# A change to a kernel

A Trainium2 kernel in raw Bass. Each change is traced through the code before it is run; then its result is given, and at the end why.

## The inputs

From the reference program:

~~~python
kernel_name = 'mk_vit_tower_postln_d4_tok_img768_r4_233254'
~~~

The reference program's inputs, by name, type and shape:

~~~text
x: float32 [32, 3, 84, 84]
L0_tok_offset_w: float32 [512, 3, 16, 16]
L0_tok_offset_b: float32 [512]
L0_tok_dconv_w: float32 [192, 3, 16, 16]
L0_tok_bn_gamma: float32 [192]
L0_tok_bn_beta: float32 [192]
L0_attn_Wq: float32 [192, 192]
L0_attn_Wkv: float32 [192, 192]
L0_attn_Wo_ctx: float32 [192, 192]
L0_attn_bo_ctx: float32 [192]
L0_attn_Wo_lat: float32 [192, 192]
L0_attn_bo_lat: float32 [192]
L0_attn_ln_g: float32 [16]
L0_attn_ln_b: float32 [16]
L0_ffn_Wg: float32 [192, 8]
L0_ffn_W1: float32 [8, 192, 1024]
L0_ffn_W2: float32 [8, 512, 192]
L1_attn_Wq: float32 [768, 192]
L1_attn_bq: float32 [768]
L1_attn_Wk: float32 [192, 192]
L1_attn_bk: float32 [192]
L1_attn_Wv: float32 [192, 192]
L1_attn_bv: float32 [192]
L1_attn_A: float32 [16, 16]
L1_attn_id_bias: float32 [48, 16]
L1_attn_sink_scalars: float32 [48, 1, 1]
L1_attn_v_nulls: float32 [4, 192]
L1_attn_Wo: float32 [4, 192, 192]
L1_attn_bo: float32 [4, 192]
L1_ffn_Wg: float32 [8, 192]
L1_ffn_bg: float32 [8]
L1_ffn_Wqkv: float32 [576, 192]
L1_ffn_bqkv: float32 [576]
L1_ffn_Wproj: float32 [192, 192]
L1_ffn_bproj: float32 [192]
L1_ffn_A: float32 [8, 16, 192]
L1_ffn_ba: float32 [8, 16]
L1_ffn_Bm: float32 [8, 576, 16]
L1_ffn_bb: float32 [8, 576]
L2_attn_qkv_w: float32 [576, 192]
L2_attn_proj_w: float32 [192, 192]
L2_attn_proj_b: float32 [192]
L2_ffn_gate_weight: float32 [16, 192]
L2_ffn_Wg: float32 [16, 768, 192]
L2_ffn_Wu: float32 [16, 768, 192]
L2_ffn_Wd: float32 [16, 192, 768]
L2_ffn_Ws_g: float32 [384, 192]
L2_ffn_Ws_u: float32 [384, 192]
L2_ffn_Ws_d: float32 [192, 384]
L3_attn_Wq: float32 [192, 192]
L3_attn_bq: float32 [192]
L3_attn_Wk: float32 [192, 192]
L3_attn_bk: float32 [192]
L3_attn_Wv: float32 [192, 192]
L3_attn_bv: float32 [192]
L3_attn_Wp: float32 [192, 192]
L3_attn_bp: float32 [192]
L3_ffn_W_qkv: float32 [576, 192]
L3_ffn_b_qkv: float32 [576]
L3_ffn_W_gate: float32 [8, 192]
L3_ffn_b_gate: float32 [8]
L3_ffn_A: float32 [8, 16, 192]
L3_ffn_B_lora: float32 [8, 576, 16]
L3_ffn_W_proj: float32 [192, 192]
L3_ffn_b_proj: float32 [192]
~~~

## The kernel

This version passes the check below. Parts that the changes do not touch are left out, as marked.

~~~python
from contextlib import ExitStack, contextmanager
import numpy as np
import concourse.bass as bass
from concourse import mybir
F32 = mybir.dt.float32
U32 = mybir.dt.uint32
TO_INTEGER = 1.5 * 2 ** 23
ALU = mybir.AluOpType
ACT = mybir.ActivationFunctionType
AX_X = mybir.AxisListType.X
IMAGES, TOKENS, DIM = 32, 25, 192
HEADS, HEAD_DIM = 12, 16
QUAD = 32
IMG_PER_TILE = 4
P = QUAD * IMG_PER_TILE
TILES = IMAGES // IMG_PER_TILE
HALVES = 2
HALF = DIM // HALVES
GROUPS = HEADS // 4
# ... lines 20 to 22 left out
class Tower:
# ... lines 24 to 37 left out
    def sb(self, name, shape):
        return self.scope.enter_context(self.nc.sbuf_tensor(self.prefix + name, shape, F32))
# ... lines 40 to 75 left out
def finish_norm(tw, name):
# ... lines 77 to 79 left out
    with nc.Block() as block:
# ... lines 81 to 90 left out
        def _(act):
            act.wait_ge(aggregated, TILES)
            nc.scalar.activation(tw.rstd[:], tw.mean_var[:, :, 1:2], ACT.Sqrt, bias=tw.eps[:]).then_inc(rooted, 1)
def rope_attention(tw, name, w, fetch):
    nc = tw.nc
    PAIRS = TILES // 2
    IMAGES_2 = 2 * IMG_PER_TILE
    PAIR_TOKENS = IMAGES_2 * TOKENS
# ... lines 99 to 101 left out
    FIRST_Q, FIRST_K, LAST = 0, 1, 2
    scale = HEAD_DIM ** -0.5
    half = P // 2
    folded, scaled_out, ones_ready = tw.sem(name + "_folded"), tw.sem(name + "_scaled_out"), tw.sem(name + "_ones")
    tokens_cleared, ends_cleared, probs_cleared, out_cleared = (tw.sem(name + x) for x in ("_tokens_cleared", "_ends_cleared", "_probs_cleared", "_out_cleared"))
    hT_in_psum, hT_ready = tw.sem(name + "_hT_in_psum"), tw.sem(name + "_hT_ready")
    in_psum, turned, rotated = ([tw.sem(f"{name}_{x}{b}") for b in range(3)] for x in ("in_psum", "turned", "rotated"))
    last_q_rotated, k_wide, k_ready = tw.sem(name + "_last_q_rotated"), tw.sem(name + "_k_wide"), tw.sem(name + "_k_ready")
    v_in_psum, v_squared, v_summed, v_logged, v_inverse, v_spread, v_ready = (tw.sem(name + x) for x in ("_v_in_psum", "_v_squared", "_v_summed", "_v_logged", "_v_inverse", "_v_spread", "_v_ready"))
    scores_in_psum, masked, row_max, shifted, probs_ready = (tw.sem(name + x) for x in ("_scores_in_psum", "_masked", "_row_max", "_shifted", "_probs"))
    pT_in_psum, pT_ready = tw.sem(name + "_pT_in_psum"), tw.sem(name + "_pT_ready")
    out_in_psum, inv_ready, out_ready = tw.sem(name + "_out_in_psum"), tw.sem(name + "_inv_ready"), tw.sem(name + "_out_ready")
    outT_in_psum, outT_ready = tw.sem(name + "_outT_in_psum"), tw.sem(name + "_outT_ready")
    y_in_psum, y_ready = tw.sem(name + "_y_in_psum"), tw.sem(name + "_y_ready")
    with ExitStack() as ctx:
        def sb(nm, shape):
            return ctx.enter_context(nc.sbuf_tensor(name + nm, shape, F32))
        def pb(nm, shape):
            return ctx.enter_context(nc.psum_tensor(name + nm, shape, F32))
        hT = sb("hT", [P, 2, HALVES, 2, P])
        parts = sb("parts", [P, 2, 3, 2, PAIR_TOKENS])
        kr = sb("kr", [P, 2, 2, IMAGES_2, QUAD])
        qT = sb("qT", [P, 2, 2, IMAGES_2, QUAD])
        kd = sb("kd", [P, 2, 2, IMAGES_2, 4, QUAD])
        v_square = sb("v_square", [P, IMG_PER_TILE * GROUPS * HEAD_DIM])
        v_rstd = sb("v_rstd", [P, 2, IMG_PER_TILE * GROUPS])
        v_rstd_wide = sb("v_rstd_wide", [P, 2, IMG_PER_TILE * GROUPS, 4])
        v_heads = sb("v_heads", [P, 4, IMG_PER_TILE, GROUPS, 4, HEAD_DIM + 1])
        probs = sb("probs", [P, 2, GROUPS, 4, QUAD])
        pT = sb("pT", [P, 2, GROUPS, P])
        top = sb("top", [P, 2, HEADS])
# ... lines 133 to 149 stand in the diff
        block.sync(fetch)
        @block.tensor
        def _(pe):
            def turn_tokens(t):
# ... lines 154 to 160 stand in the diff
            def project(f, b):
# ... lines 162 to 171 stand in the diff
                        mm = nc.tensor.matmul(bank_of[b][:, turn * PAIR_TOKENS:(turn + 1) * PAIR_TOKENS], w["qk"][:, k, b, turn, :], tokens,
                                              start=(k == 0), stop=(k == 1))
                mm.then_inc(in_psum[b], 1)
            def project_values(t):
# ... lines 176 to 188 stand in the diff
            def score(t):
                f, z = t // 2, t % 2
                pe.wait_ge(rotated[FIRST_Q], f + 1)
                pe.wait_ge(k_wide, f + 1)
# ... lines 193 to 204 stand in the diff
                pe.wait_ge(probs_ready, t + 1)
                if t >= 2:
                    pe.wait_ge(outT_ready, t - 1)
                for g in range(GROUPS):
                    mm = nc.tensor.transpose(bank_t[:, g * P:(g + 1) * P], probs[:, t % 2, g].rearrange("p a n -> p (a n)"), tw.identity[:])
                mm.then_inc(pT_in_psum, 1)
# ... lines 211 to 218 stand in the diff
                        mm = nc.tensor.matmul(bank_o[at, g * WIDE:(g + 1) * WIDE], pT[:, t % 2, g, at], v_heads[:, t % 4, j, g, :, :], start=True, stop=True)
                mm.then_inc(out_in_psum, 1)
            def turn_out(t):
                pe.wait_ge(out_ready, t + 1)
                pe.wait_ge(pT_ready, min(t + 2, TILES))
                if t:
                    pe.wait_ge(outT_ready, t)
                for k in range(HALVES):
                    mm = nc.tensor.transpose(ps_outT[:, k * P:(k + 1) * P], out[:, t % 2, k * HALF:(k + 1) * HALF], tw.identity[:])
# ... lines 228 to 234 stand in the diff
                    pe.wait_ge(scaled_out, 2)
                for c in range(2):
                    for k in range(HALVES):
                        mm = nc.tensor.matmul(ps_y, outT[:, t % 2, c, k].rearrange("q j n -> q (j n)"), w["proj"][:, c, k, :],
                                              start=(c == 0 and k == 0), stop=(c == 1 and k == 1))
# ... lines 240 to 249 stand in the diff
                if 0 <= i < TILES:
                    score(i)
                if 1 <= i <= TILES:
# ... lines 253 to 269 stand in the diff
        def _(dve):
            nc.vector.memset(hT[HALF:P], 0.0).then_inc(tokens_cleared, 1)
            nc.vector.memset(qT[:, :, :, :, TOKENS:QUAD], 0.0)
            nc.vector.memset(kd[:, :, :, :, :, TOKENS:QUAD].rearrange("p z b i a n -> p (z b i a) n"), 0.0).then_inc(ends_cleared, 1)
            sums = v_heads[:, :, :, :, :, HEAD_DIM].rearrange("p t j g a -> p (t j g) a")
            nc.vector.tensor_copy(sums, w["row_head"][:].unsqueeze(1).to_broadcast([P, 4 * IMG_PER_TILE * GROUPS, 4]))
# ... lines 276 to 279 left out
            def turn(f, b):
                dve.wait_ge(in_psum[b], f + 1)
                if f >= 2:
                    dve.wait_ge(rotated[b], f - 1)
# ... lines 284 to 297 stand in the diff
                    dve.wait_ge(v_ready, t - 1)
                nc.vector.tensor_reduce(v_rstd[:, t % 2, :], v_square[:].rearrange("p (x d) -> p x d", d=HEAD_DIM), AX_X, ALU.add).then_inc(v_summed, 1)
            def store_values(t):
                dve.wait_ge(v_inverse, t + 1)
                columns = IMG_PER_TILE * GROUPS
                nc.vector.tensor_tensor(v_rstd_wide[:, t % 2], v_rstd[:, t % 2, :].unsqueeze(2).to_broadcast([P, columns, 4]),
                                        w["row_head"][:].unsqueeze(1).to_broadcast([P, columns, 4]), ALU.mult).then_inc(v_spread, 1)
                dve.wait_ge(v_spread, t + 1)
# ... lines 306 to 312 stand in the diff
                dve.wait_ge(probs_cleared, 1)
                by_group = top[:, t % 2].rearrange("p (g a) -> p g a", g=GROUPS)
                shape = [P, GROUPS, 4, TOKENS]
                if t >= 2:
                    dve.wait_ge(pT_in_psum, t - 1)
                x = probs[:, t % 2, :, :, 0:TOKENS]
                nc.vector.tensor_tensor(x, ps_s, w["mask"][:].unsqueeze(1).unsqueeze(1).to_broadcast(shape), ALU.add).then_inc(masked, 1)
                dve.wait_ge(masked, t + 1)
                nc.vector.tensor_reduce(by_group, x, AX_X, ALU.max).then_inc(row_max, 1)
                dve.wait_ge(row_max, t + 1)
                nc.vector.tensor_tensor(x, x, by_group.unsqueeze(3).to_broadcast(shape), ALU.subtract).then_inc(shifted, 1)
            def divide(t):
                dve.wait_ge(out_in_psum, t + 1)
                nc.vector.reciprocal(inv_sum[:, t % 2].unsqueeze(2), ps_o[:, :, HEAD_DIM:HEAD_DIM + 1]).then_inc(inv_ready, 1)
                dve.wait_ge(inv_ready, t + 1)
                if t >= 2:
                    dve.wait_ge(outT_in_psum, t - 1)
                nc.vector.tensor_tensor(out[:, t % 2].rearrange("p (h d) -> p h d", d=HEAD_DIM), ps_o[:, :, 0:HEAD_DIM],
                                        inv_sum[:, t % 2].unsqueeze(2).to_broadcast([P, HEADS, HEAD_DIM]), ALU.mult).then_inc(out_ready, 1)
            def add_residual(t):
                dve.wait_ge(y_in_psum, t + 1)
# ... lines 334 to 363 stand in the diff
        def _(act):
            def store_tokens(t):
# ... lines 366 to 379 stand in the diff
                act.wait_ge(v_logged, t + 1)
                nc.scalar.activation(v_rstd[:, t % 2, :], v_rstd[:, t % 2, :], ACT.Exp, scale=-0.5).then_inc(v_inverse, 1)
            def exponent(t):
                act.wait_ge(shifted, t + 1)
                x = probs[:, t % 2, :, :, 0:TOKENS].rearrange("p g a n -> p (g a) n")
                nc.scalar.activation(x, x, ACT.Exp, scale=scale).then_inc(probs_ready, 1)
            def store_probs(t):
# ... lines 387 to 389 left out
                nc.scalar.copy(pT[:, t % 2].rearrange("p g n -> p (g n)"), bank_t[:, 0:GROUPS * P]).then_inc(pT_ready, 1)
# ... lines 391 to 401 left out
            for i in range(-2, TILES + 2):
                f, z = i // 2 + 1, i % 2
                if 0 <= i < TILES:
                    square_values(i)
# ... lines 406 to 413 stand in the diff
                    store_tokens(2 * f + 2 + z)
        @block.gpsimd
        def _(pool):
            nc.gpsimd.memset(outT[:], 0.0).then_inc(out_cleared, 1)
            nc.gpsimd.memset(probs[:, :, :, :, TOKENS:QUAD].rearrange("p z g a n -> p (z g a) n"), 0.0).then_inc(probs_cleared, 1)
            def add(rows, to, f, b):
                p = parts[rows, f % 2, b]
                return nc.gpsimd.tensor_tensor(to[rows, f % 2, b // 2, :, 0:TOKENS], by_image(p[:, 0, :]), by_image(p[:, 1, :]), ALU.add)
            everything, low, high = slice(0, P), slice(0, half), slice(half, P)
            for f in range(PAIRS):
# ... lines 424 to 445 stand in the diff
    PAIR_TOKENS = 2 * IMG_PER_TILE * TOKENS
    WIDE = 4 * (HEAD_DIM + 1)
    scale = HEAD_DIM ** -0.5
    adapted, unit = kind == "adapted", kind == "unit"
# ... lines 450 to 455 left out
    q_ready, k_first, k_scaled, k_ready, k_wide = (tw.sem(name + x) for x in ("_q_ready", "_k_first", "_k_scaled", "_k_ready", "_k_wide"))
    v_in_psum, v_act, v_dve = tw.sem(name + "_v_in_psum"), tw.sem(name + "_v_act"), tw.sem(name + "_v_dve")
    scores_in_psum, row_max, shifted, probs_ready = (tw.sem(name + x) for x in ("_scores_in_psum", "_row_max", "_shifted", "_probs"))
    pT_in_psum, pT_ready = tw.sem(name + "_pT_in_psum"), tw.sem(name + "_pT_ready")
    out_in_psum, inv_ready, out_ready = tw.sem(name + "_out_in_psum"), tw.sem(name + "_inv_ready"), tw.sem(name + "_out_ready")
    outT_in_psum, outT_ready = tw.sem(name + "_outT_in_psum"), tw.sem(name + "_outT_ready")
    y_in_psum, y_ready = tw.sem(name + "_y_in_psum"), tw.sem(name + "_y_ready")
    with ExitStack() as ctx:
        def sb(nm, shape):
            return ctx.enter_context(nc.sbuf_tensor(name + nm, shape, F32))
        def pb(nm, shape):
            return ctx.enter_context(nc.psum_tensor(name + nm, shape, F32))
# ... lines 468 to 477 left out
        qT = sb("qT", [P, 2, 2, 2 * IMG_PER_TILE, QUAD])
        kd = sb("kd", [P, 2, 2, 2 * IMG_PER_TILE, 4, TOKENS])
        v_heads = sb("v_heads", [P, 4, IMG_PER_TILE, GROUPS, 4, HEAD_DIM + 1])
# ... lines 481 to 486 left out
        bank_h, bank_a, bank_b = pb("bank_h", [P, 512]), pb("bank_a", [P, 512]), pb("bank_b", [P, 512])
        bank_s, bank_t, bank_o = pb("bank_s", [P, GROUPS, 512]), pb("bank_t", [P, 512]), pb("bank_o", [P, 512])
        ps_v = bank_h[:, 0:IMG_PER_TILE * GROUPS * (HEAD_DIM + 1)].rearrange("p (x d) -> p x d", d=HEAD_DIM + 1)
        ps_s = bank_s[:, :, 0:4 * TOKENS].rearrange("p g (a n) -> p g a n", n=TOKENS)
        ps_o = bank_o[:, 0:GROUPS * WIDE].rearrange("p (h d) -> p h d", d=HEAD_DIM + 1)
        ps_outT = bank_t[0:HALF, 0:HALVES * P]
        ps_y = bank_o[:, 0:DIM]
        half = P // 2
        ps_q = (bank_a[:, 0:PAIR_TOKENS], bank_a[0:half, PAIR_TOKENS:2 * PAIR_TOKENS])
        ps_k = (bank_b[:, 0:PAIR_TOKENS], bank_a[half:P, PAIR_TOKENS:2 * PAIR_TOKENS])
        ps_down = bank_b[:, PAIR_TOKENS:2 * PAIR_TOKENS]
# ... lines 498 to 502 left out
        def image_tokens(t, k, j):
            at = slice(QUAD * j, QUAD * (j + 1))
            return given.hT[0:ROWS[k], k, t, at] if adapted else hT[0:ROWS[k], t // 2 % 2, k, t % 2, at]
# ... lines 506 to 509 left out
        def _(pe):
            def turn_tokens(f):
                pe.wait_ge(normed, 2 * f + 2)
                if f:
                    pe.wait_ge(v_act, 2 * f)
                    pe.wait_ge(v_dve, 2 * f)
                for k in range(HALVES):
                    for z in range(2):
                        mm = nc.tensor.transpose(bank_h[0:HALF, (2 * k + z) * P:(2 * k + z + 1) * P], h[:, 2 * f + z, k * HALF:(k + 1) * HALF], tw.identity[:])
                mm.then_inc(hT_in_psum, 1)
# ... lines 520 to 526 left out
            def project(f, ps, at):
                for k in range(HALVES):
                    mm = nc.tensor.matmul(ps, w["qk"][0:ROWS[k], k, at:at + P], pair_tokens(f, k), start=(k == 0), stop=(k == 1 and not adapted))
                if adapted:
                    mm = nc.tensor.matmul(ps, w["up_qk"][:, at:at + P], mixT[:, f % 2, :, 0:TOKENS], start=False, stop=True)
                return mm
            def project_queries_keys(f):
# ... lines 534 to 541 left out
                project(f, bank_b[:, 0:PAIR_TOKENS], P).then_inc(b_in_psum, 1)
                if f:
                    pe.wait_ge(q_ready, f)
                    pe.wait_ge(k_ready, f)
                project(f, bank_a[:, 0:PAIR_TOKENS], 0)
                project(f, bank_a[:, PAIR_TOKENS:2 * PAIR_TOKENS], 2 * P).then_inc(a_in_psum, 1)
            def sum_squares(f):
# ... lines 549 to 551 left out
                for x in range(2):
                    nc.tensor.matmul(bank_h[:, x * PAIR_TOKENS:(x + 1) * PAIR_TOKENS], w["same_head"][:], square[:, f % 2, x, :], start=True, stop=True)
                nc.tensor.matmul(bank_b[:, PAIR_TOKENS:2 * PAIR_TOKENS], w["same_head"][:], square[:, f % 2, 2, :], start=True, stop=True).then_inc(sums_in_psum, 1)
            def project_values(t):
# ... lines 556 to 564 left out
                for j in range(IMG_PER_TILE):
                    for k in range(HALVES):
                        for a in range(4):
                            mm = nc.tensor.matmul(ps_v[QUAD * a:QUAD * (a + 1), GROUPS * j:GROUPS * (j + 1), :], image_tokens(t, k, j), w["v"][0:ROWS[k], k, a, :],
                                                  start=(k == 0), stop=(k == 1 and not adapted))
                    if adapted:
                        for a in range(4):
                            mm = nc.tensor.matmul(ps_v[QUAD * a:QUAD * (a + 1), GROUPS * j:GROUPS * (j + 1), :], mixT[:, t // 2 % 2, t % 2 * IMG_PER_TILE + j, :],
                                                  w["up_v"][:, a, :], start=False, stop=True)
                mm.then_inc(v_in_psum, 1)
            def score(t):
                f, z = t // 2, t % 2
                pe.wait_ge(q_ready, f + 1)
                pe.wait_ge(k_ready, f + 1)
# ... lines 579 to 582 left out
                for g in range(GROUPS):
                    rows = slice(half, P) if g == 1 else slice(0, half)
                    for j in range(IMG_PER_TILE):
                        mm = nc.tensor.matmul(bank_s[QUAD * j:QUAD * (j + 1), g, 0:4 * TOKENS], qT[rows, f % 2, g // 2, z * IMG_PER_TILE + j, :],
                                              kd[rows, f % 2, g // 2, z * IMG_PER_TILE + j, :, :], start=True, stop=True)
                mm.then_inc(scores_in_psum, 1)
# ... lines 589 to 595 left out
            def mix_values(t):
# ... lines 597 to 599 left out
                if t >= 2:
                    pe.wait_ge(y_ready, t - 1)
                for g in range(GROUPS):
                    for j in range(IMG_PER_TILE):
                        at = slice(QUAD * j, QUAD * (j + 1))
                        mm = nc.tensor.matmul(bank_o[at, g * WIDE:(g + 1) * WIDE], pT[:, t % 2, g, at], v_heads[:, t % 4, j, g, :, :], start=True, stop=True)
                mm.then_inc(out_in_psum, 1)
            def turn_out(t):
                pe.wait_ge(out_ready, t + 1)
# ... lines 609 to 614 left out
            def project_out(t):
                pe.wait_ge(outT_ready, t + 1)
                pe.wait_ge(out_ready, min(t + 2, TILES))
                if t:
                    pe.wait_ge(y_ready, t)
                nc.tensor.matmul(ps_y, outT[:, t % 2, 0, :], w["proj"][0:HALF + 1, 0, :], start=True, stop=False)
                nc.tensor.matmul(ps_y, outT[0:HALF, t % 2, 1, :], w["proj"][0:HALF, 1, :], start=False, stop=True).then_inc(y_in_psum, 1)
# ... lines 622 to 625 left out
            for i in range(-2, TILES + 2):
                f, z = i // 2 + 1, i % 2
                ahead = f < PAIRS
# ... lines 629 to 647 left out
        def _(dve):
# ... lines 649 to 654 left out
            if unit:
# ... lines 656 to 660 left out
                nc.vector.tensor_tensor(by_head, by_head, mean[:].unsqueeze(2).to_broadcast([HALF, HALVES * 2 * HEADS, HEAD_DIM]), ALU.subtract).then_inc(centred, 1)
            nc.vector.memset(outT[HALF:HALF + 1, :, 0], 1.0).then_inc(ones_ready, 1)
            def mix_adapters(f):
                dve.wait_ge(down_in_psum, f + 1)
                dve.wait_ge(cleared, 4)
                if f >= 2:
                    dve.wait_ge(v_in_psum, 2 * f - 2)
# ... lines 668 to 674 left out
            def store_keys(f):
                if f >= 2:
                    dve.wait_ge(scores_in_psum, 2 * f - 2)
                    if unit:
                        dve.wait_ge(k_wide, f - 1)
                if unit:
                    dve.wait_ge(inverse, 2 * f + 2)
                    nc.vector.tensor_tensor(k_unit[:, f % 2, 0], ps_k[0], inv_std[:, f % 2, 1], ALU.mult).then_inc(k_first, 1)
                    nc.vector.tensor_tensor(k_unit[half:P, f % 2, 1], ps_k[1], inv_std[half:P, f % 2, 2], ALU.mult).then_inc(k_scaled, 1)
                    nc.vector.tensor_tensor(qT[:, f % 2, 0, :, 0:TOKENS], by_image(ps_q[0]), by_image(inv_std[:, f % 2, 0]), ALU.mult)
                    nc.vector.tensor_tensor(qT[0:half, f % 2, 1, :, 0:TOKENS], by_image(ps_q[1]), by_image(inv_std[0:half, f % 2, 2]), ALU.mult).then_inc(q_ready, 1)
                    dve.wait_ge(k_scaled, f + 1)
                    diagonal(slice(half, P), f, 1, k_unit[half:P, f % 2, 1]).then_inc(k_ready, 1)
                else:
# ... lines 689 to 691 left out
                    diagonal(slice(half, P), f, 1, ps_k[1]).then_inc(k_ready, 1)
            def store_values(t):
                dve.wait_ge(v_in_psum, t + 1)
# ... lines 695 to 701 left out
            def shift(t):
                dve.wait_ge(scores_in_psum, t + 1)
                dve.wait_ge(cleared, 4)
                by_group = top[:, t % 2].rearrange("p (g a) -> p g a", g=GROUPS)
                nc.vector.tensor_reduce(by_group, ps_s, AX_X, ALU.max).then_inc(row_max, 1)
# ... lines 707 to 711 left out
            def divide(t):
                dve.wait_ge(out_in_psum, t + 1)
                nc.vector.reciprocal(inv_sum[:, t % 2].unsqueeze(2), ps_o[:, :, HEAD_DIM:HEAD_DIM + 1]).then_inc(inv_ready, 1)
# ... lines 715 to 717 left out
                nc.vector.tensor_tensor(out[:, t % 2].rearrange("p (h d) -> p h d", d=HEAD_DIM), ps_o[:, :, 0:HEAD_DIM],
                                        inv_sum[:, t % 2].unsqueeze(2).to_broadcast([P, HEADS, HEAD_DIM]), ALU.mult).then_inc(out_ready, 1)
            def add_residual(t):
                dve.wait_ge(y_in_psum, t + 1)
                nc.vector.tensor_tensor(tw.y[:, t, :], ps_y, residual(t), ALU.add).then_inc(y_ready, 1)
# ... lines 723 to 726 left out
            for i in range(-2, TILES + 2):
                f, z = i // 2 + 1, i % 2
                ahead = f < PAIRS
# ... lines 730 to 746 left out
        def _(act):
# ... lines 748 to 808 left out
            for i in range(-2, TILES + 2):
                f, z = i // 2 + 1, i % 2
                ahead = f < PAIRS
# ... lines 812 to 844 left out
BRANCHES = 4
ALL_HEADS = BRANCHES * HEADS
def branch_attention(tw, name, w):
    nc = tw.nc
    PAIRS = TILES // 2
    UNITS = BRANCHES * GROUPS
    PREP = ALL_HEADS * HEAD_DIM // P
    ITEMS = IMG_PER_TILE * GROUPS
    QUERIES = BRANCHES * TOKENS
    ROW = HALF + 1
    PAIR_TOKENS = 2 * IMG_PER_TILE * TOKENS
# ... lines 856 to 861 left out
    k_in_psum, k_turned, k_ready = tw.sem(name + "_k_in_psum"), tw.sem(name + "_k_turned"), tw.sem(name + "_k_ready")
    k_squared, k_summed, k_var, k_rstd, k_scaled = (tw.sem(name + x) for x in ("_k_squared", "_k_summed", "_k_var", "_k_rstd", "_k_scaled"))
    kT_in_psum, kT_ready = tw.sem(name + "_kT_in_psum"), tw.sem(name + "_kT_ready")
    v_in_psum, v_act, v_dve = tw.sem(name + "_v_in_psum"), tw.sem(name + "_v_act"), tw.sem(name + "_v_dve")
    q_in_psum, q_ready = tw.sem(name + "_q_in_psum"), tw.sem(name + "_q_ready")
    scores_in_psum, masked, magnitude, exped = (tw.sem(name + x) for x in ("_scores_in_psum", "_masked", "_magnitude", "_exped"))
    logged, softened, gated = tw.sem(name + "_logged"), tw.sem(name + "_softened"), tw.sem(name + "_gated")
    out_in_psum, inv_ready, out_ready = tw.sem(name + "_out_in_psum"), tw.sem(name + "_inv_ready"), tw.sem(name + "_out_ready")
    outT_in_psum, outT_ready = tw.sem(name + "_outT_in_psum"), tw.sem(name + "_outT_ready")
    y_in_psum, y_ready = tw.sem(name + "_y_in_psum"), tw.sem(name + "_y_ready")
    with ExitStack() as ctx:
        def sb(nm, shape):
            return ctx.enter_context(nc.sbuf_tensor(name + nm, shape, F32))
        def pb(nm, shape):
            return ctx.enter_context(nc.psum_tensor(name + nm, shape, F32))
# ... lines 877 to 889 left out
        qT = sb("qT", [P, 2, GROUPS, BRANCHES, PAIR_TOKENS])
        v_heads = sb("v_heads", [P, 4, IMG_PER_TILE, GROUPS, 4, HEAD_DIM + 1])
# ... lines 892 to 896 left out
        bank_s = pb("bank_s", [P, 3, 512])
        bank_q = pb("bank_q", [P, 512])
        bank_h = pb("bank_h", [P, 512])
        bank_k = pb("bank_k", [P, 512])
        bank_o = pb("bank_o", [P, 2, 512])
        ps_hT = bank_h[0:HALF, :]
        ps_v = bank_h[:, 0:ITEMS * (HEAD_DIM + 1)].rearrange("p (x d) -> p x d", d=HEAD_DIM + 1)
        ps_k = bank_k[:, 0:2 * DIM].rearrange("p (z h d) -> p z h d", z=2, d=HEAD_DIM)
        ps_kT = bank_k[:, 0:GROUPS * P].rearrange("p (x n) -> p x n", n=QUAD)
        ps_y = bank_o[:, 0, 0:DIM]
        OUT_COLS = 4 * (HEAD_DIM + 1)
# ... lines 908 to 917 left out
        def _(pe):
            def turn_tokens(f):
                pe.wait_ge(normed, 2 * f + 2)
                if f:
                    pe.wait_ge(v_act, 2 * f)
                    pe.wait_ge(v_dve, 2 * f)
                for k in range(HALVES):
                    for z in range(2):
                        mm = nc.tensor.transpose(ps_hT[:, (2 * k + z) * P:(2 * k + z + 1) * P], h[:, (2 * f + z) % 6, k * HALF:(k + 1) * HALF], tw.identity[:])
                mm.then_inc(hT_in_psum, 1)
# ... lines 928 to 949 left out
            def project_queries(f, u):
                g, half = u // 2, u % 2
# ... lines 952 to 969 left out
            def score(t):
# ... lines 971 to 975 left out
                for j in range(IMG_PER_TILE):
                    for g in range(GROUPS):
                        x = j * GROUPS + g
                        at = (z * IMG_PER_TILE + j) * TOKENS
# ... lines 980 to 984 left out
            def mix_values(t):
# ... lines 986 to 991 left out
                for j in range(IMG_PER_TILE):
                    for g in range(GROUPS):
                        at = (j % 2 * GROUPS + g) * OUT_COLS
# ... lines 995 to 997 left out
            def turn_out(t):
                pe.wait_ge(out_ready, t + 1)
                for j in range(IMG_PER_TILE):
                    for k in range(HALVES):
                        turned = bank_o[0:HALF, j // 2, k * 2 * QUERIES:(k + 1) * 2 * QUERIES].rearrange("q (c i n) -> q c i n", c=BRANCHES, i=2)
# ... lines 1003 to 1021 left out
            for b in range(-1, PAIRS):
                f, s, t = b + 1, 2 * b, 2 * b + 2
                back, ahead = b >= 0, f < PAIRS
# ... lines 1025 to 1061 left out
        def _(dve):
# ... lines 1063 to 1105 left out
            def turn_queries(f, u):
                g, half = u // 2, u % 2
# ... lines 1108 to 1129 left out
            def mask(t):
# ... lines 1131 to 1152 left out
            for b in range(-1, PAIRS):
                f, s, t = b + 1, 2 * b, 2 * b + 2
                back, ahead = b >= 0, f < PAIRS
# ... lines 1156 to 1194 left out
        def _(act):
# ... lines 1196 to 1241 left out
            for b in range(-1, PAIRS):
                f, s, t = b + 1, 2 * b, 2 * b + 2
                back, ahead = b >= 0, f < PAIRS
# ... lines 1245 to 1262 left out
        def _(pool):
# ... lines 1264 to 1269 left out
            def scale_keys(t):
                z, half = t % 2, HEAD_DIM // 2
# ... lines 1272 to 1283 left out
GRID = 5
TILE_TOKENS = IMG_PER_TILE * TOKENS
KPOINTS = PATCH * PATCH
KHALVES = KPOINTS // P
CHANNELS = 3
IMAGE = 84
MARGIN = 2
WINDOW = PATCH + 2 * MARGIN
HALF_COLS = PATCH // KHALVES
WINDOW_X = HALF_COLS + 2 * MARGIN
# ... lines 1294 to 1301 left out
PER_BANK = 512 // (IMG_PER_TILE * CHANNELS * WINDOW_X)
def offsets(tw, k, w, load_rest):
# ... lines 1304 to 1316 left out
    with tw.scratch(), nc.psum_tensor("ps_conv", [P, 2, 512], F32) as ps_conv, nc.psum_tensor("ps_turn", [P, 2, 512], F32) as ps_turn:
# ... lines 1318 to 1320 left out
        with nc.Block() as block:
# ... lines 1322 to 1330 left out
            def _(pe):
# ... lines 1332 to 1337 left out
                def turn(t, p):
                    pe.wait_ge(s["pos"], n(t))
                    pe.wait_ge(s["posT"], n(t) - 2)
                    for h in range(KHALVES):
                        mm = nc.tensor.transpose(ps_turn[:, p, h * TILE_TOKENS:(h + 1) * TILE_TOKENS], pos[:, p, 1, h * P:(h + 1) * P],
                                                 tw.identity[0:TILE_TOKENS, 0:TILE_TOKENS])
                    mm.then_inc(s["turned"], 1)
# ... lines 1345 to 1395 left out
def sample(tw, k, w):
# ... lines 1397 to 1428 left out
    with tw.scratch():
# ... lines 1430 to 1436 left out
        with nc.psum_tensor("ps_rows", [P, 2, 4, 512], F32) as ps, nc.Block() as block:
# ... lines 1438 to 1544 left out
def any_far(tw, k):
    nc = tw.nc
    reduced, compared, joined, turned, done = (tw.sem("far_" + x) for x in ("reduced", "compared", "joined", "turned", "done"))
# ... lines 1548 to 1550 left out
    with nc.psum_tensor("ps_far", [1, 512], F32) as ps, nc.Block() as block:
# ... lines 1552 to 1568 left out
def project_and_norm(tw, k, w, load_late):
# ... lines 1570 to 1573 left out
    with tw.scratch(), ExitStack() as ctx:
        ps = ctx.enter_context(nc.psum_tensor("ps_tok", [HALF, HALVES, 2, 512], F32))
        ps_y = ctx.enter_context(nc.psum_tensor("ps_tok_y", [P, 2, 512], F32))
# ... lines 1577 to 1627 left out
                    nc.vector.tensor_copy(tw.y[:, t, :], ps_y[:, t % 2, 0:DIM]).then_inc(s["y_ready"], 1)
# ... lines 1629 to 1653 left out
def front(tw, m, name, wg, experts, pair=True, fetch=None):
    nc = tw.nc
    s = {k: tw.sem("front_" + k) for k in "normed hT_in_psum hT_ready gated logits_ready".split()}
    with nc.psum_tensor(name + "ps_hT", [HALF, 2, 512], F32) as ps_hT, \
            nc.psum_tensor(name + "ps_gate", [P, 512], F32) as ps_gate, nc.Block() as block:
# ... lines 1659 to 1677 left out
            def turn(t):
                pe.wait_ge(s["normed"], t + 1)
                if t >= 2:
                    pe.wait_ge(s["hT_ready"], t - 1)
                for k in range(HALVES):
                    mm = nc.tensor.transpose(ps_hT[:, t % 2, k * P:(k + 1) * P], m.h[:, t, k * HALF:(k + 1) * HALF], tw.identity[:])
                mm.then_inc(s["hT_in_psum"], 1)
# ... lines 1685 to 1729 left out
    shape = [P, TILES, 8]
# ... lines 1731 to 1742 left out
    shape = [P, TILES, 8]
# ... lines 1744 to 1763 left out
def spread_gate(tw, m, name, biased):
    nc = tw.nc
    expanded, turned = tw.sem(name + "_expanded"), tw.sem(name + "_turned")
    RANK = P // 8
    with nc.sbuf_tensor(name + "_wide", [P, TILES, 8, RANK], F32) as wide, nc.psum_tensor(name + "_ps_spread", [P, 2, 512], F32) as ps, \
# ... lines 1769 to 1805 left out
    turned, picked, ranked = tw.sem(name + "_turned"), tw.sem(name + "_picked"), tw.sem(name + "_ranked")
# ... lines 1807 to 1864 left out
        def pb(nm):
            return ctx.enter_context(nc.psum_tensor(name + nm, [P, 2, 512], F32))
        x = lists.x
        ranks = sb("ranks", [P, 2, 2, IMAGES * TOKENS])
        count, shift = sb("count", [C, 8, 2]), sb("shift", [C, 8, 2])
# ... lines 1870 to 1928 left out
            def turn(e):
                pe.wait_ge(gathered[e], 32)
                if e >= 2:
                    pe.wait_ge(s["xT_ready"], e - 1)
                for h in range(HALVES):
                    for k in range(2):
                        mm = nc.tensor.transpose(ps_x[:, e % 2, h, k * C:(k + 1) * C], x[0:C, e, k, h * HALF:(h + 1) * HALF], tw.identity[0:C, 0:C])
                mm.then_inc(s["x_in_psum"], 1)
# ... lines 1937 to 2058 left out
        self.row, self.shift = tw.sb("choice_row", [16, self.slots]), tw.sb("choice_shift", [16, self.slots])
# ... lines 2060 to 2077 left out
        def pb(nm):
            return ctx.enter_context(nc.psum_tensor(name + nm, [P, 2, 512], F32))
# ... lines 2080 to 2089 left out
        rows = choice.y_rows.rearrange("(t p) n -> p t n", p=P)
# ... lines 2091 to 2125 left out
            def turn(e):
                pe.wait_ge(gathered[e], 16)
                if e >= 2:
                    pe.wait_ge(s["xT_ready"], e - 1)
                for k in range(HALVES):
                    mm = nc.tensor.transpose(ps_x[:, e % 2, k, :], x[:, e, k * HALF:(k + 1) * HALF], tw.identity[0:C, 0:C])
                mm.then_inc(s["x_in_psum"], 1)
# ... lines 2133 to 2312 left out
        def weight(nm, src, shape, group=late):
# ... lines 2314 to 2393 left out
        rows = PADDED_ROWS
# ... lines 2395 to 2477 left out
    rows = padded.transpose(0, 2, 1, 3).reshape(TILES, IMG_PER_TILE, PADDED, CHANNELS, PADDED)
# ... lines 2479 to 2483 left out
    at = lambda i, size: slice(MARGIN + size * i, MARGIN + size * (i + 1))
# ... lines 2485 to 2495 left out
    column, half = np.arange(WINDOW_X), np.arange(KHALVES)
# ... lines 2497 to 2516 left out
    blocked = np.where((np.arange(QUAD) < context)[:, None] & (token >= context)[None], -1e30, 0.0).astype(np.float32)
# ... lines 2518 to 2520 left out
    def with_bias(weight, bias, extra=None):
# ... lines 2522 to 2555 left out
        at = slice(TOKENS, TOKENS + BRANCHES)
# ... lines 2557 to 2561 left out
    half = HEAD_DIM // 2
# ... lines 2563 to 2591 left out
    row = np.arange(P)
# ... lines 2593 to 2614 left out
~~~

## The check

Each version is built for the chip and then run in the instruction-level simulator with its race detector on. The run must end, and the outputs must be finite and agree with the reference within bounds. A version can fail by a data race, a semaphore race, a deadlock, NaN or inf, wrong values, a read of memory that it has not written, or a refusal by the build. The simulator fills memory that was never written with NaN and refuses most reads of bytes that still belong to an earlier tile. The race detector takes semaphore waits and drains, with what follows from them, as order. Queue order serves between TensorE's matmuls and transposes, except in the row-tile case below; on another engine it does not order a compute instruction's write after an earlier compute instruction's read, whatever the distance. It also counts as data races, when nothing orders them, two engines on one PSUM bank and 32-partition quadrant, reads included; two matmuls from different row tiles of one tiling mode into one bank and quadrant; and two Pool instructions in which different Q7 cores both read or both write the same 16 partitions, the cores being counted from each operand's start partition. A wait on an engine's compute instruction covers its earlier compute instructions. Most reads of SBUF or PSUM bytes last written under another tensor's name are refused, padding included.

## Change 1, to the kernel above

~~~diff
--- before.py
+++ after.py
@@ -133,17 +133,19 @@
         inv_sum = sb("inv_sum", [P, 2, HEADS])
         out = sb("out", [P, 2, DIM])
         outT = sb("outT", [P, 2, 2, HALVES, IMG_PER_TILE, QUAD])
-        bank_h, bank_a, bank_b = pb("bank_h", [P, 512]), pb("bank_a", [P, 512]), pb("bank_b", [P, 512])
-        bank_s, bank_t, bank_o = pb("bank_s", [P, GROUPS, 512]), pb("bank_t", [P, 512]), pb("bank_o", [P, 512])
+        bank_v = [pb("bank_v0", [P, 512]), pb("bank_v1", [P, 512])]
+        bank_a, bank_b = pb("bank_a", [P, 512]), pb("bank_b", [P, 512])
+        bank_s, bank_t, bank_o, bank_y = pb("bank_s", [P, 512]), pb("bank_t", [P, 512]), pb("bank_o", [P, 512]), pb("bank_y", [P, 512])
         v_cols = IMG_PER_TILE * GROUPS * HEAD_DIM
-        ps_v = bank_h[:, 0:v_cols].rearrange("p (x d) -> p x d", d=HEAD_DIM)
+        ps_v = [bank[:, 0:v_cols].rearrange("p (x d) -> p x d", d=HEAD_DIM) for bank in bank_v]
         ps_hT = bank_a[0:HALF, 0:2 * P]
-        ps_s = bank_s[:, :, 0:4 * TOKENS].rearrange("p g (a n) -> p g a n", n=TOKENS)
+        group_cols = 4 * TOKENS
+        ps_s = bank_s[:, 0:GROUPS * group_cols].rearrange("p (g a n) -> p g a n", g=GROUPS, n=TOKENS)
         ps_o = bank_o[:, 0:GROUPS * WIDE].rearrange("p (h d) -> p h d", d=HEAD_DIM + 1)
         ps_outT = bank_t[0:HALF, 0:HALVES * P]
-        ps_y = bank_o[:, 0:DIM]
-        ps_bias = bank_s[HALF:HALF + 1, 0, 0:2 * DIM]
-        bank_of = {FIRST_Q: bank_a, FIRST_K: bank_b, LAST: bank_b}
+        ps_y = bank_y[:, 0:DIM]
+        ps_bias = bank_y[HALF:HALF + 1, 0:2 * DIM]
+        bank_of = {FIRST_K: bank_b, LAST: bank_a, FIRST_Q: bank_b}
         def by_image(x):
             return x.rearrange("p (i n) -> p i n", n=TOKENS)
         block = ctx.enter_context(nc.Block())
@@ -154,7 +156,7 @@
                 if t:
                     pe.wait_ge(hT_ready, t)
                 if t >= 2:
-                    pe.wait_ge(turned[FIRST_Q], t // 2)
+                    pe.wait_ge(turned[LAST], t // 2)
                 for k in range(HALVES):
                     mm = nc.tensor.transpose(ps_hT[:, k * P:(k + 1) * P], tw.y[:, t, k * HALF:(k + 1) * HALF], tw.identity[:])
                 mm.then_inc(hT_in_psum, 1)
@@ -162,10 +164,10 @@
                 pe.wait_ge(hT_ready, 2 * f + 2)
                 if not f:
                     pe.wait_ge(tokens_cleared, 1)
-                if b == LAST:
+                if b == FIRST_Q:
                     pe.wait_ge(turned[FIRST_K], f + 1)
                 elif f:
-                    pe.wait_ge(turned[FIRST_Q if b == FIRST_Q else LAST], f)
+                    pe.wait_ge(turned[FIRST_Q if b == FIRST_K else LAST], f)
                 for turn in range(2):
                     for k in range(HALVES):
                         tokens = hT[:, f % 2, k].rearrange("q z (j n) -> q (z j) n", n=QUAD)[:, :, 0:TOKENS]
@@ -176,13 +178,13 @@
                 f, z = t // 2, t % 2
                 pe.wait_ge(k_wide, f + 1)
                 pe.wait_ge(k_ready, f + 1)
-                if t:
-                    pe.wait_ge(v_ready, t)
+                if t >= 2:
+                    pe.wait_ge(v_ready, t - 1)
                 else:
                     pe.wait_ge(ends_cleared, 1)
                 for j in range(IMG_PER_TILE):
                     first, last = (kd[:, f % 2, block, z * IMG_PER_TILE + j].rearrange("q a n -> q (a n)") for block in range(2))
-                    to = ps_v[:, GROUPS * j:GROUPS * (j + 1), :].rearrange("n g d -> n (g d)")
+                    to = ps_v[t % 2][:, GROUPS * j:GROUPS * (j + 1), :].rearrange("n g d -> n (g d)")
                     nc.tensor.matmul(to[:, 0:2 * HEAD_DIM], first, w["centre"][:, 0:2 * HEAD_DIM], start=True, stop=True)
                     mm = nc.tensor.matmul(to[:, 2 * HEAD_DIM:], last[0:half], w["centre"][0:half, 0:HEAD_DIM], start=True, stop=True)
                 mm.then_inc(v_in_psum, 1)
@@ -193,12 +195,10 @@
                 pe.wait_ge(k_ready, f + 1)
                 if t:
                     pe.wait_ge(masked, t)
-                else:
-                    pe.wait_ge(folded, 2)
                 for g in range(GROUPS):
                     rows = slice(half, P) if g == 1 else slice(0, half)
                     for j in range(IMG_PER_TILE):
-                        mm = nc.tensor.matmul(bank_s[QUAD * j:QUAD * (j + 1), g, 0:4 * TOKENS], qT[rows, f % 2, g // 2, z * IMG_PER_TILE + j, :],
+                        mm = nc.tensor.matmul(bank_s[QUAD * j:QUAD * (j + 1), g * group_cols:(g + 1) * group_cols], qT[rows, f % 2, g // 2, z * IMG_PER_TILE + j, :],
                                               kd[rows, f % 2, g // 2, z * IMG_PER_TILE + j, :, 0:TOKENS], start=True, stop=True)
                 mm.then_inc(scores_in_psum, 1)
             def turn_probs(t):
@@ -211,8 +211,8 @@
             def mix_values(t):
                 pe.wait_ge(pT_ready, t + 1)
                 pe.wait_ge(v_ready, t + 1)
-                if t >= 2:
-                    pe.wait_ge(y_ready, t - 1)
+                if t:
+                    pe.wait_ge(out_ready, t)
                 for g in range(GROUPS):
                     for j in range(IMG_PER_TILE):
                         at = slice(QUAD * j, QUAD * (j + 1))
@@ -228,7 +228,6 @@
                 mm.then_inc(outT_in_psum, 1)
             def project_out(t):
                 pe.wait_ge(outT_ready, t + 1)
-                pe.wait_ge(out_ready, min(t + 2, TILES))
                 if t:
                     pe.wait_ge(y_ready, t)
                 else:
@@ -240,10 +239,6 @@
                 mm.then_inc(y_in_psum, 1)
             turn_tokens(0)
             turn_tokens(1)
-            for c in range(2):
-                for k in range(HALVES):
-                    mm = nc.tensor.matmul(ps_bias[:, c * DIM:(c + 1) * DIM], w["shift"][:], w["proj"][0:HALF, c, k, :], start=(k == 0), stop=(k == 1))
-            mm.then_inc(folded, 1)
             for i in range(-2, TILES + 2):
                 f, z = i // 2 + 1, i % 2
                 ahead = f < PAIRS
@@ -253,17 +248,22 @@
                     turn_probs(i - 1)
                 if ahead and z == 0:
                     project(f, FIRST_K)
-                    project(f, FIRST_Q)
+                    project(f, LAST)
                 if 1 <= i <= TILES:
                     mix_values(i - 1)
+                if ahead and z == 0:
+                    project(f, FIRST_Q)
                 if i >= 2:
                     turn_out(i - 2)
-                if ahead and z == 0:
-                    project(f, LAST)
+                if i == -2:
+                    for c in range(2):
+                        for k in range(HALVES):
+                            mm = nc.tensor.matmul(ps_bias[:, c * DIM:(c + 1) * DIM], w["shift"][:], w["proj"][0:HALF, c, k, :], start=(k == 0), stop=(k == 1))
+                    mm.then_inc(folded, 1)
+                if f + 1 < PAIRS:
+                    turn_tokens(2 * f + 2 + z)
                 if 0 <= i + 1 < TILES:
                     project_values(i + 1)
-                if f + 1 < PAIRS:
-                    turn_tokens(2 * f + 2 + z)
                 if i >= 2:
                     project_out(i - 2)
         @block.vector
@@ -284,14 +284,6 @@
                 pair = lambda x: x.rearrange("p (s i n) -> p s i n", s=2, n=TOKENS)
                 nc.vector.tensor_tensor(pair(parts[:, f % 2, b].rearrange("p s n -> p (s n)")), pair(bank_of[b][:, 0:2 * PAIR_TOKENS]),
                                         w["cos_sin"][:].unsqueeze(2).to_broadcast([P, 2, IMAGES_2, TOKENS]), ALU.mult).then_inc(turned[b], 1)
-            def spread_last_keys(f):
-                dve.wait_ge(rotated[LAST], f + 1)
-                if f >= 2:
-                    dve.wait_ge(scores_in_psum, 2 * f - 2)
-                    dve.wait_ge(v_in_psum, 2 * f - 2)
-                shape = [half, IMAGES_2, 4, TOKENS]
-                nc.vector.tensor_tensor(kd[0:half, f % 2, 1, :, :, 0:TOKENS], kr[half:P, f % 2, 1, :, 0:TOKENS].unsqueeze(2).to_broadcast(shape),
-                                        w["head_mask"][half:P, :].unsqueeze(1).unsqueeze(3).to_broadcast(shape), ALU.mult).then_inc(k_ready, 1)
             def sum_values(t):
                 dve.wait_ge(v_squared, t + 1)
                 if t >= 2:
@@ -306,7 +298,7 @@
                 if t >= 4:
                     dve.wait_ge(out_in_psum, t - 3)
                 shape = [P, columns, 4, HEAD_DIM]
-                nc.vector.tensor_tensor(v_heads[:, t % 4, :, :, :, 0:HEAD_DIM].rearrange("p j g a d -> p (j g) a d"), ps_v.unsqueeze(2).to_broadcast(shape),
+                nc.vector.tensor_tensor(v_heads[:, t % 4, :, :, :, 0:HEAD_DIM].rearrange("p j g a d -> p (j g) a d"), ps_v[t % 2].unsqueeze(2).to_broadcast(shape),
                                         v_rstd_wide[:, t % 2].unsqueeze(3).to_broadcast(shape), ALU.mult).then_inc(v_ready, 1)
             def shift(t):
                 dve.wait_ge(scores_in_psum, t + 1)
@@ -334,30 +326,29 @@
                 nc.vector.tensor_tensor(tw.y[:, t, :], ps_y, tw.y[:, t, :], ALU.add).then_inc(y_ready, 1)
                 dve.wait_ge(y_ready, t + 1)
                 nc.vector.bn_stats(tw.moments[:, t, :], tw.y[:, t, :])
+            def fold_norm():
+                dve.wait_ge(folded, 1)
+                bias = w["proj"][HALF:HALF + 1, :, 0, :]
+                nc.vector.tensor_tensor(bias, bias, ps_bias.rearrange("q (c n) -> q c n", c=2), ALU.add).then_inc(folded, 1)
+                rows = w["proj"][0:HALF].rearrange("q c k n -> q (c k n)")
+                nc.vector.tensor_scalar(rows, rows, w["gain"][:], None, ALU.mult).then_inc(scaled_out, 2)
             for i in range(-2, TILES + 2):
                 f, z = i // 2 + 1, i % 2
                 ahead = f < PAIRS
                 if 0 <= i < TILES:
+                    sum_values(i)
                     shift(i)
-                if 0 <= i < TILES:
-                    sum_values(i)
+                if ahead and z == 0:
+                    turn(f, FIRST_K)
+                    turn(f, LAST)
                 if 1 <= i <= TILES:
                     divide(i - 1)
                 if ahead and z == 0:
-                    turn(f, FIRST_K)
                     turn(f, FIRST_Q)
-                if ahead and z == 1:
-                    spread_last_keys(f)
-                if i == -1:
-                    dve.wait_ge(folded, 1)
-                    bias = w["proj"][HALF:HALF + 1, :, 0, :]
-                    nc.vector.tensor_tensor(bias, bias, ps_bias.rearrange("q (c n) -> q c n", c=2), ALU.add).then_inc(folded, 1)
-                    rows = w["proj"][0:HALF].rearrange("q c k n -> q (c k n)")
-                    nc.vector.tensor_scalar(rows, rows, w["gain"][:], None, ALU.mult).then_inc(scaled_out, 2)
                 if 0 <= i < TILES:
                     store_values(i)
-                if ahead and z == 0:
-                    turn(f, LAST)
+                if i == -1:
+                    fold_norm()
                 if i >= 2:
                     add_residual(i - 2)
         @block.scalar
@@ -366,14 +357,13 @@
                 act.wait_ge(hT_in_psum, t + 1)
                 f, z = t // 2, t % 2
                 if f >= 2:
-                    act.wait_ge(in_psum[LAST], f - 1)
                     act.wait_ge(in_psum[FIRST_Q], f - 1)
                 nc.scalar.copy(hT[0:HALF, f % 2, :, z, :], ps_hT.rearrange("q (k n) -> q k n", n=P)).then_inc(hT_ready, 1)
             def square_values(t):
                 act.wait_ge(v_in_psum, t + 1)
                 if t:
                     act.wait_ge(v_summed, t)
-                nc.scalar.activation(v_square[:], bank_h[:, 0:v_cols], ACT.Square).then_inc(v_squared, 1)
+                nc.scalar.activation(v_square[:], bank_v[t % 2][:, 0:v_cols], ACT.Square).then_inc(v_squared, 1)
             def invert_values(t):
                 act.wait_ge(v_summed, t + 1)
                 nc.scalar.activation(v_rstd[:, t % 2, :], v_rstd[:, t % 2, :], ACT.Ln, scale=1.0 / HEAD_DIM, bias=tw.eps[:]).then_inc(v_logged, 1)
@@ -406,8 +396,8 @@
                 if 1 <= i <= TILES:
                     store_probs(i - 1)
                 if 0 <= i < TILES:
+                    invert_values(i)
                     exponent(i)
-                    invert_values(i)
                 if i >= 2:
                     store_out(i - 2)
                 if f + 1 < PAIRS:
@@ -424,22 +414,25 @@
                 pool.wait_ge(turned[FIRST_K], f + 1)
                 if f >= 2:
                     pool.wait_ge(scores_in_psum, 2 * f - 2)
-                    pool.wait_ge(k_ready, f - 1)
+                    pool.wait_ge(v_in_psum, 2 * f - 2)
                 add(everything, kr, f, FIRST_K).then_inc(rotated[FIRST_K], 1)
-                pool.wait_ge(turned[FIRST_Q], f + 1)
+                pool.wait_ge(turned[LAST], f + 1)
                 pool.wait_ge(rotated[FIRST_K], f + 1)
-                add(everything, qT, f, FIRST_Q).then_inc(rotated[FIRST_Q], 1)
+                add(high, kr, f, LAST).then_inc(rotated[LAST], 1)
+                pool.wait_ge(rotated[LAST], f + 1)
+                shape = [half, IMAGES_2, 4, TOKENS]
+                nc.gpsimd.tensor_tensor(kd[0:half, f % 2, 1, :, :, 0:TOKENS], kr[half:P, f % 2, 1, :, 0:TOKENS].unsqueeze(2).to_broadcast(shape),
+                                        w["head_mask"][half:P, :].unsqueeze(1).unsqueeze(3).to_broadcast(shape), ALU.mult).then_inc(k_ready, 1)
+                pool.wait_ge(k_ready, f + 1)
                 shape = [P, IMAGES_2, 4, TOKENS]
-                if f >= 2:
-                    pool.wait_ge(v_in_psum, 2 * f - 2)
                 nc.gpsimd.tensor_tensor(kd[:, f % 2, 0, :, :, 0:TOKENS], kr[:, f % 2, 0, :, 0:TOKENS].unsqueeze(2).to_broadcast(shape),
                                         w["head_mask"][:].unsqueeze(1).unsqueeze(3).to_broadcast(shape), ALU.mult).then_inc(k_wide, 1)
-                pool.wait_ge(turned[LAST], f + 1)
                 pool.wait_ge(k_wide, f + 1)
                 add(low, qT, f, LAST).then_inc(last_q_rotated, 1)
                 pool.wait_ge(last_q_rotated, f + 1)
-                add(high, kr, f, LAST).then_inc(rotated[LAST], 1)
-                pool.wait_ge(rotated[LAST], f + 1)
+                pool.wait_ge(turned[FIRST_Q], f + 1)
+                add(everything, qT, f, FIRST_Q).then_inc(rotated[FIRST_Q], 1)
+                pool.wait_ge(rotated[FIRST_Q], f + 1)
 def attention(tw, name, kind, w, given=None):
     nc = tw.nc
     PAIRS = TILES // 2
~~~

### Trace

1. Hunks in order.
 - Banks: `bank_h` becomes `bank_v0/1`, `bank_s` shrinks from `[P, GROUPS, 512]` to `[P, 512]`, `bank_y` is new, and `ps_y`/`ps_bias` move to it. `bank_of` is now K:b, LAST:a, Q:b.
 - `turn_tokens`, `project`: waits on `turned` renamed for the new bank sharing.
 - `project_values`: bank `t % 2`, wait `v_ready` at t-1.
 - `score`: `folded` wait dropped, output columns `g * group_cols` in one bank.
 - `mix_values`: waits `out_ready` t. `project_out`: one `out_ready` wait dropped.
 - PE loop: bias fold, `project` and `turn_tokens` moved.
 - DVE: `spread_last_keys` removed, `ps_v[t % 2]`, `fold_norm` added, loop reordered.
 - ACT: `in_psum[LAST]` wait dropped, `bank_v[t % 2]`, invert before exponent.
 - Pool: order is now K add, LAST high, last-key spread, wide spread, LAST low, Q add.

2. Bank space: v0, v1, a, b, s, t, o, y make eight 2 KiB banks, the same count as 3 + 3 + 2 before. `bank_s` holds 3 * 100 = 300 fp32 columns, within 512. `ps_bias` uses 384 columns and `ps_y` 192. All fit.

3. `bank_a` and `bank_b` reuse. At f = 0, `project(0, FIRST_K)` fills b, `project(0, LAST)` fills a after `hT_ready` 2, so ACT has read `ps_hT`. `project(0, FIRST_Q)` waits `turned[FIRST_K]` 1. `turn_tokens(2)` waits `turned[LAST]` 1 before writing a. For f = 1, K waits `turned[FIRST_Q]` 1 and LAST waits `turned[LAST]` 1. Each reader of a or b is covered.

4. Value banks. `project_values(2)` writes `bank_v0` after `v_ready` 1. That increment belongs to `store_values(0)`, which follows `v_inverse` 1, which follows `v_summed` and the ACT Square read. Both readers of `bank_v0` are ordered. `project_values(1)` takes the else branch and writes `bank_v1`, which has no earlier user. `w["centre"]` products with 128 rows and with 64 rows land in one bank; these are different tiling modes, so the stated clause about one mode is not met there.

5. Score: can its three groups share one bank?
 - g = 0 uses `rows = slice(0, half)`, i.e. partitions 0-63, tile row 0. g = 1 uses `slice(half, P)`, partitions 64-127, tile row 64. g = 2 uses 0-63 again.
 - Each has K = 64 and M = `QUAD` = 32, so the tiling mode is the same and the row tile differs.
 - Before, the target was `bank_s[QUAD * j:QUAD * (j + 1), g, 0:4 * TOKENS]` with a 512-column row for each g, so g = 0 and g = 1 wrote different banks.
 - Now t = 0, j = 0: g = 0 writes partitions 0-31, columns 0-99 of `bank_s`; g = 1 writes partitions 0-31, columns 100-199 of that same bank. j = 1, 2, 3 repeat this in the other quadrants.
 - Between them stand only the other g = 0 matmuls. The waits `rotated[FIRST_Q]`, `k_wide`, `k_ready` and `masked` come before the g loop, none inside it.
 - Does queue order help? The Trainium skill's PSUM page says that different row tiles may not access one bank at the same time, that software must synchronise them, and that such writes into one bank and quadrant raise the collision, even though the columns are disjoint. The check likewise takes no queue order across row tiles of one tiling mode that write one bank and quadrant.
 - So g = 0 against g = 1, and g = 1 against g = 2, are unordered conflicting writes, on every t.

6. Is `score(0)` reached? PE at i = -2 projects f = 0, issues the bias matmuls and `turn_tokens(2)`. DVE at i = -2 runs turn K, LAST, Q, matching. Pool for f = 0 needs only `turned[...]` 1 and its own semaphores, ending with `rotated[FIRST_Q]` 1. At i = -1 `project_values(0)` needs `k_wide` 1 and `k_ready` 1, both from Pool. `fold_norm` needs `folded` 1, issued at i = -2. `score(0)` then has all its waits.

7. Later progress. At i = 0, DVE `sum_values(0)` needs ACT Square of `v_in_psum` 1, then `shift(0)` needs the scores; PE has issued both. ACT inverts, then exponentiates. At i = 2, `mix_values(1)` needs `v_ready` 2 and `pT_ready` 2, produced by `store_values(1)` in the previous DVE trip and `store_probs(1)` in the same ACT trip. `turn(2, FIRST_Q)` stands after `divide(1)` on DVE, as `project(2, FIRST_Q)` stands after `mix_values(1)` on PE. No cycle appears. The last trips i = 8, 9 only drain mix, turn_out and project_out.

8. `parts` reuse: `rotated[LAST]` is now incremented before `add(low, qT, f, LAST)` reads `parts`. Could `turn(2, LAST)` overwrite slot 0 early? It waits `in_psum[LAST]` 3, issued by PE after `score(0)`, which waited `rotated[FIRST_Q]` 1, and that Pool add follows `last_q_rotated` 1. The order holds through that chain.

9. Pool spread across halves: input partitions 64-127, output 0-63. The wait `rotated[LAST]` precedes it and `k_ready` follows it, so the different core mapping is separated on both sides. For f = 2, `scores_in_psum` 2 and `v_in_psum` 2 protect `kd` and `qT` from earlier readers.

10. Remaining reuse. `mix_values(t)` waits `out_ready` t, so `divide(t-1)` has left `bank_o`. `project_out(0)` waits `scaled_out` 2, after DVE read `ps_bias`; later ones wait `y_ready` t. `store_tokens(4)` waits `in_psum[FIRST_Q]` 1, the last project of f = 0, which covers the LAST one. These close.

11. Weighing: every semaphore chain examined holds, space fits and no cycle was found. The fault is step 5, certain on the first `score` and independent of timing: row tiles 0 and 64 write one `bank_s` bank and quadrant with no semaphore between them. The forecast is a data race of the PSUM bank kind, met at `score(0)`.

Verdict before the run: it fails with a data race (chance of passing: 4 in 100).

### Result

The version failed with a data race.

~~~text
PsumBankConflict: PSUM bank conflict (core 0): PE WRITE(L0_attnbank_s) and the earlier PE WRITE(L0_attnbank_s) both use PSUM bank 4, partitions 0-31, and nothing orders them: the earlier instruction is PE instruction #538 and engine PE is only synchronized with PE instructions through #527. PSUM collision: two Tensor Engine matmuls from different row tiles (stationary operands at SBUF partitions 0 and 64, tiling mode 64x32) write the same PSUM bank quadrant (partitions 0-31 and 0-31) without ordering. The PE array runs different row tiles of one tiling mode concurrently; on trn2 this is NRT error 1004 (PSUM_COLLISION) at 4 or more fp32 columns per matmul and silently wrong sums at 1-2 columns.
Prior Instruction I-1980 :  PE Matmult wait:S[stage1_L0_attn_k_ready]>=1 out=[dt.float32@L0_attnbank_s_set:[[512, 32], [1, 100]]] in=[dt.float32@L0_attnkd_set:[[4096, 64], [32, 4], [1, 25]], dt.float32@L0_attnqT_set:[[1024, 64], [1, 32]]] start_tensor_calc=True stop_tensor_calc=True tile_size=(64, 32) tile_position=(0, 0) 
Current Instruction I-1984 :  PE Matmult out=[dt.float32@L0_attnbank_s_set+100:[[512, 32], [1, 100]]] in=[dt.float32@L0_attnkd_set+262144:[[4096, 64], [32, 4], [1, 25]], dt.float32@L0_attnqT_set+65536:[[1024, 64], [1, 32]]] start_tensor_calc=True stop_tensor_calc=True tile_size=(64, 32) tile_position=(64, 0) 
~~~

## Trying a fix

Step 5 found this. The message's prior I-1980 (stationary partition 0, columns 0-99) and current I-1984 (partition 64, columns 100-199) are `g = 0` and `g = 1` in bank 4, partitions 0-31, and PE is synchronized only through #527. One completion wait between the row tiles is needed.

~~~diff
--- before.py
+++ after.py
@@ -110,4 +110,5 @@
     v_in_psum, v_squared, v_summed, v_logged, v_inverse, v_spread, v_ready = (tw.sem(name + x) for x in ("_v_in_psum", "_v_squared", "_v_summed", "_v_logged", "_v_inverse", "_v_spread", "_v_ready"))
     scores_in_psum, masked, row_max, shifted, probs_ready = (tw.sem(name + x) for x in ("_scores_in_psum", "_masked", "_row_max", "_shifted", "_probs"))
+    low_rows_scored = tw.sem(name + "_low_rows_scored")
     pT_in_psum, pT_ready = tw.sem(name + "_pT_in_psum"), tw.sem(name + "_pT_ready")
     out_in_psum, inv_ready, out_ready = tw.sem(name + "_out_in_psum"), tw.sem(name + "_inv_ready"), tw.sem(name + "_out_ready")
@@ -196,6 +197,9 @@
                 if t:
                     pe.wait_ge(masked, t)
-                for g in range(GROUPS):
+                for g in (0, 2, 1):
                     rows = slice(half, P) if g == 1 else slice(0, half)
+                    if g == 1:
+                        mm.then_inc(low_rows_scored, 1)
+                        pe.wait_ge(low_rows_scored, t + 1)
                     for j in range(IMG_PER_TILE):
                         mm = nc.tensor.matmul(bank_s[QUAD * j:QUAD * (j + 1), g * group_cols:(g + 1) * group_cols], qT[rows, f % 2, g // 2, z * IMG_PER_TILE + j, :],
~~~

Groups 0 and 2 share row tile 0, where queue order serves. Group 1 starts only after the last of their matmuls has incremented `low_rows_scored`, and the next tile's group 0 follows `masked`. The count rises once per tile, so `t + 1` is exact, and the wait depends only on PE work already issued. No bank is added. The risks are the one extra semaphore and a fault in the reordered pipeline that the first one hid; the printed chains close. Chance of passing: 86 in 100.

The patched version passed the check.

The run confirms that one completion wait between the row tiles, with group 1 moved last, clears the conflict, and the check reports no second fault behind it; the patched version was not run on a chip. The patch cures the fault and keeps all eight banks. It gives up the overlap of group 1 with groups 0 and 2. Another place to mend is the banks: group 1 in its own, with `ps_y` back in `bank_o`. That would also need a new place for `ps_bias` and waits on `y_ready` and `out_ready` that keep the mixed values and `ps_y` apart in `bank_o`.

## Why change 1 failed

The deciding rule stands in the stated check and the Trainium skill's PSUM page: queue order does not order matmul writes from different row tiles of one tiling mode into one bank and quadrant, and disjoint columns do not help. Before the change each group had its own bank, so the same operands were harmless.

A chip would be harmed: the skill page records error 1004 for such writes at 4 or more fp32 columns, and these have 100 (this kernel was not run on one).

The trace in hindsight. The forecast was right, for the right cause. Step 5 decided it.

Step 7 is false in one place: "The last trips i = 8, 9 only drain mix, turn_out and project_out". At i = 8 the condition `1 <= i <= TILES` also runs `turn_probs(7)`.

The result settles that `score(0)` is reached. The later orders in steps 7 to 10 were not settled by that run. The patched version keeps them, and it passed the simulator.

To carry over. When a change packs matmul outputs that had separate PSUM banks into one, check the start partition of each stationary operand: outputs from different row tiles of one tiling mode need separate banks or quadrants, or a semaphore wait or drain between them, even at disjoint columns.
